# A change to a kernel

A Trainium2 kernel in raw Bass. Each change is traced through the code before it is run; then its result is given, and at the end why.

## The inputs

From the reference program:

~~~python
kernel_name = 'mk_pixart_seq_d4_seqx_r8_9d4382'
~~~

The reference program's inputs, by name, type and shape:

~~~text
x: float32 [16, 56, 128]
cond_1024: float32 [16, 128]
ctx_1024: float32 [16, 1500, 128]
L0_xcond_ln_gamma: float32 [128]
L0_xcond_ln_beta: float32 [128]
L0_xcond_Wq: float32 [128, 128]
L0_xcond_Wk: float32 [128, 128]
L0_xcond_Wv: float32 [128, 128]
L0_xcond_router_W: float32 [384, 3]
L0_xcond_router_b: float32 [3]
L0_xcond_e_w1: float32 [3, 384, 256]
L0_xcond_e_b1: float32 [3, 256]
L0_xcond_e_w2: float32 [3, 256, 128]
L0_xcond_e_b2: float32 [3, 128]
L0_xcond_gate_w1: float32 [384, 128]
L0_xcond_gate_b1: float32 [128]
L0_xcond_gate_w2: float32 [128, 128]
L0_xcond_gate_b2: float32 [128]
L0_xcond_out_w: float32 [128, 128]
L0_xcond_out_b: float32 [128]
L1_xcond_Wq: float32 [128, 128]
L1_xcond_bq: float32 [128]
L1_xcond_Wkv: float32 [128, 256]
L1_xcond_bkv: float32 [256]
L1_xcond_Wp: float32 [128, 128]
L1_xcond_bp: float32 [128]
L1_xcond_Wss_q: float32 [128, 256]
L1_xcond_bss_q: float32 [256]
L1_xcond_Wss_kv: float32 [128, 256]
L1_xcond_bss_kv: float32 [256]
L2_xcond_W_mod: float32 [128, 768]
L2_xcond_b_mod: float32 [768]
L2_xcond_W_qkv: float32 [128, 384]
L2_xcond_b_qkv: float32 [384]
L2_xcond_W_proj: float32 [128, 128]
L2_xcond_b_proj: float32 [128]
L2_xcond_W_qc: float32 [128, 128]
L2_xcond_b_qc: float32 [128]
L2_xcond_W_kvc: float32 [128, 256]
L2_xcond_b_kvc: float32 [256]
L2_xcond_W_cproj: float32 [128, 128]
L2_xcond_b_cproj: float32 [128]
L2_xcond_W_mlp1: float32 [128, 512]
L2_xcond_b_mlp1: float32 [512]
L2_xcond_W_mlp2: float32 [512, 128]
L2_xcond_b_mlp2: float32 [128]
L3_xcond_ln1_g: float32 [128]
L3_xcond_ln1_b: float32 [128]
L3_xcond_aff1_w: float32 [128, 256]
L3_xcond_aff1_b: float32 [256]
L3_xcond_ln2_g: float32 [128]
L3_xcond_ln2_b: float32 [128]
L3_xcond_aff2_w: float32 [128, 256]
L3_xcond_aff2_b: float32 [256]
L3_xcond_sa_qw: float32 [128, 128]
L3_xcond_sa_qb: float32 [128]
L3_xcond_sa_kw: float32 [128, 128]
L3_xcond_sa_kb: float32 [128]
L3_xcond_sa_vw: float32 [128, 128]
L3_xcond_sa_vb: float32 [128]
L3_xcond_sa_ow: float32 [128, 128]
L3_xcond_sa_ob: float32 [128]
L3_xcond_ca_qw: float32 [128, 128]
L3_xcond_ca_qb: float32 [128]
L3_xcond_ca_kw: float32 [128, 128]
L3_xcond_ca_kb: float32 [128]
L3_xcond_ca_vw: float32 [128, 128]
L3_xcond_ca_vb: float32 [128]
L3_xcond_ca_ow: float32 [128, 128]
L3_xcond_ca_ob: float32 [128]
L3_xcond_ffn_w1: float32 [128, 512]
L3_xcond_ffn_b1: float32 [512]
L3_xcond_ffn_w2: float32 [512, 128]
L3_xcond_ffn_b2: float32 [128]
~~~

## The kernel

This version passes the check below. Parts that the changes do not touch are left out, as marked.

~~~python
from collections import namedtuple
from contextlib import ExitStack
import concourse.bass as bass
from concourse import mybir
F32 = mybir.dt.float32
F16 = mybir.dt.float16
ALU = mybir.AluOpType
ACT = mybir.ActivationFunctionType
AX = mybir.AxisListType
B, T, D = 16, 56, 128
S = 1500
C = 12
KC = S // C
NT = 3
TC = C // NT
TK = S // NT
# ... lines 17 to 39 left out
CTX_BANK, MOD_BANK = 6, 5
CHAIN_BANK, SV_BANK, SELF_PV = 7, 6, D
CX_ROWS = ((0, 112), (112, KC))
LOADED = 16 * len(CX_ROWS)
HB = B // 2
# ... lines 45 to 80 left out
NM = 14
NORM = [("mean",), ("var",), ("spread",)]
def norm(k):
    return [(kind[0], k) for kind in NORM]
HIDDEN = [("hid", j) for j in range(DFF // D)]
QK = [("q", 0), ("k", 0)]
CHAINS = {
    ("entry", 1): norm(1) + [("cq", 0)],
    ("cross", 1): [("out", 0)] + norm(2) + QK,
    ("self", 2): [("out", 0)] + norm(3) + [("cq", 0)],
    ("cross", 2): [("out", 0)] + norm(4) + HIDDEN + [("ffn", 0)] + norm(5) + QK,
    ("self", 3): [("out", 0), ("cq", 0)],
    ("cross", 3): [("out", 0)] + norm(6) + HIDDEN + [("ffn", 0), ("rows", 0)],
# ... lines 94 to 99 left out
def chain_steps():
    steps, count = {}, dict(step_ready=0, step_done=0, step_done_act=0, step_fed=0, step_fed_act=0, step_root=0)
# ... lines 102 to 104 left out
    for stage, layer, u in CHAIN_ORDER:
        chain, was = [], None
        for kind, arg in CHAINS[stage, layer]:
# ... lines 108 to 110 left out
            elif kind in ("spread", "q") or kind == "out" or (kind, arg) == ("hid", 0) or (kind, layer) == ("cq", 1):
                fed = counted("step_fed")
            elif kind == "mean" and ((was == "out" and stage == "self") or (was == "ffn" and layer == 2)):
# ... lines 114 to 144 left out
def build(nc, x, cond, ctx, w, out, layers=4):
    with ExitStack() as stack:
        sems = {}
        def sem(name):
            if name not in sems:
                sems[name] = stack.enter_context(nc.semaphore(name))
            return sems[name]
        def sb(name, shape, dt=F32):
            return stack.enter_context(nc.sbuf_tensor(name, shape, dt))
        PS = stack.enter_context(nc.psum_tensor("PS", [128, 8, 512], F32))
        W = {}
# ... lines 156 to 158 left out
        for name in FIRST_WEIGHTS:
            W[name] = first_w[:, at:at + w[name].shape[1]].unsqueeze(1)
            at += w[name].shape[1]
        for name in WEIGHTS:
            if name not in FIRST_WEIGHTS:
                rows, cols = w[name].shape
                W[name] = sb(name, [128, rows // 128, cols])
        w1 = sb("w1", [128, E, 3, 2 * D])
        w2 = sb("w2", [128, E, 2, D])
# ... lines 168 to 190 left out
        to_dims = sb("to_dims", [128, 2, D])
        to_sums = sb("to_sums", [128, 2, D])
        parity = sb("parity", [PW, 2])
        pair_mask = sb("pair_mask", [PW, 2, D])
        eps = sb("eps", [128, 2])
        wkT = sb("wkT", [128, D])
        cond_sb = sb("cond_sb", [B, D])
        condT = sb("condT", [128, B])
        silu_t = sb("silu_t", [128, B])
        siluT = sb("siluT", [128, B])
        mod = sb("mod", [128, NM, B])
        X = sb("X", [128, R])
        A_first = sb("A_first", [128, 4, R])
# ... lines 204 to 210 stand in the diff
        cx0 += [v_sb[:, p, :, :, :].rearrange("p c r w -> p (c r w)")[:, 0:C * D].rearrange("p (c d) -> p c d", c=C)
                for p in range(2)]
        xrows = cxT[0:PW, 0:RT * D].rearrange("p (k d) -> p k d", k=RT)
        mean_all = sb("mean_all", [KC, B, C])
        var_all = sb("var_all", [KC, B, C])
        std_all = sb("std_all", [KC, B, C])
        rstd_all = sb("rstd_all", [KC, 2, B, C])
        stats = sb("stats", [KC, C, 6])
        aggr = sb("aggr", [KC, C, 2])
        norm_b = sb("norm_b", [KC, 2, 2, C])
        mod_b = sb("mod_b", [128, 2, 2])
        k_full = sb("k_full", [128, 2, S])
        k_hi = sb("k_hi", [128, S], F16)
        k_lo = sb("k_lo", [128, S], F16)
        k_st = sb("k_st", [128, 2, QUAD, S], F16)
# ... lines 226 to 229 left out
        k_dram = nc.dram_tensor("k_dram", [2 * QUAD, 2 * DH, len(PARTS), S], F16).ap()
        q_dram = nc.dram_tensor("q_dram", [2 * QUAD, 2 * DH, len(PARTS), B, PW], F16).ap()
# ... lines 232 to 237 left out
        probs = q_parts[0:KC, 0:RING * R].rearrange("p (n r) -> p n r", n=RING)
        q_split = sb("q_split", [128, 2, HB * PW], F16)
        qh, ql = [q_split[:, k, :].rearrange("p (b h t) -> p b h t", b=HB, h=2) for k in range(2)]
        qk_b = sb("qk_b", [128, 2, T])
        p0 = A_first[0:T, :, :].rearrange("p k r -> p (k r)")[:, 0:2 * S].rearrange("p (a s) -> p a s", a=2)
        pT0 = probs[0:KC, 0, 0:C * T]
# ... lines 244 to 251 left out
        v2_b = A[0][0:PW, 0:4 * D].rearrange("p (a s d) -> p a s d", a=2, s=2)
# ... lines 253 to 257 left out
        out_rows = [t[0:PW, 0:RT // 2 * D].rearrange("p (k d) -> p k d", d=D) for t in A[7:9]]
        s_mx = sb("s_mx", [T, NH])
        def ge(eng, name, value=1):
            if not (isinstance(value, int) and value <= 0):
                eng.wait_ge(sem(name), value)
# ... lines 263 to 267 left out
        def ahead(misc, steps, bank):
            for b, k in steps:
                misc((b, 0, b), k, bank)
# ... lines 271 to 299 left out
        def hspread(k, u):
            return mod[:, k, HB * u:HB * u + HB].unsqueeze(2).to_broadcast([128, HB, T])
        def by_batch(t):
            return t[:, :].rearrange("p (b t) -> p b t", b=B)
        def spread(k):
            return mod[:, k, :].unsqueeze(2).to_broadcast([128, B, T])
# ... lines 306 to 320 stand in the diff
            1: (W["L1_xcond_Wq"][:, 0, :], col("L1_xcond_bq")),
            2: (W["L2_xcond_W_qc"][:, 0, :], col("L2_xcond_b_qc")),
            3: (W["L3_xcond_ca_qw"][:, 0, :], col("L3_xcond_ca_qb")),
        }
        def cq_input(layer, u):
            return {1: hcols(A[4], u), 2: xh_h, 3: hcols(X, u)}[layer]
        SELF = {
            2: (0, [W["L2_xcond_W_qkv"][:, 0, k * D:(k + 1) * D] for k in range(3)],
                [col("L2_xcond_b_qkv", k) for k in range(3)],
                W["L2_xcond_W_proj"][:, 0, :], col("L2_xcond_b_proj")),
            3: (1, [W[f"L3_xcond_sa_{k}w"][:, 0, :] for k in "qkv"],
                [col(f"L3_xcond_sa_{k}b") for k in "qkv"],
                W["L3_xcond_sa_ow"][:, 0, :], col("L3_xcond_sa_ob")),
# ... lines 334 to 348 left out
        def _(sp):
            sp.dma_start(xrows[:, :, :], x.rearrange("b t d -> (b t) d").rearrange("(k p) d -> p k d", p=PW))\
              .then_inc(sem("x_loaded"), 16)
            sp.dma_start(cond_sb[:, :], cond).then_inc(sem("cond_loaded"), 16)
            vector_loads(sp, VECTORS[0::2], "vec_loaded")
            sp.dma_start(router_b[:, :], w["L0_xcond_router_b"].rearrange("(o e) -> o e", o=1).to_broadcast([128, E]))\
              .then_inc(sem("vec_loaded"), 16)
            def store_rows(u):
                ge(sp, *STEPS["cross", 3, u][-1].done)
                sp.dma_start(out.rearrange("b t d -> (b t) d")[u * HR:(u + 1) * HR].rearrange("(k p) d -> p k d", p=PW),
                             out_rows[u]).then_inc(sem("stored"), 16)
            for layer in range(layers):
                n0 = B * (layer - 1)
                def fetch(dst, b, signal):
                    rows = ctx[bass.ds(b, 1)].rearrange("o (p c) d -> (o p) c d", p=KC)
                    for lo, hi in CX_ROWS:
# ... lines 365 to 370 stand in the diff
                    else:
                        ge(sp, "cxT_ready", NT * (n0 + b - 1))
                    fetch(cx[:, p, :, :], b, f"cx_loaded{p}")
                def load0(b, r):
                    ge(sp, "ev_ready", b - 3)
                    ge(sp, "bn_done", b - 3)
                    fetch(cx0[r], b, f"cx0_loaded{r}")
                if layer == 0:
                    for b in range(4):
                        load0(b, b)
                    for name in WEIGHTS:
                        if name not in FIRST_WEIGHTS:
                            sp.dma_start(W[name][:, :, :], w[name].rearrange("(k p) n -> p k n", p=128))\
                              .then_inc(sem("w_loaded"), 16)
                    for e in range(E):
                        sp.dma_start(w1[:, e, :, :], w["L0_xcond_e_w1"][e].rearrange("(k p) n -> p k n", p=128))\
                          .then_inc(sem("w_loaded"), 16)
                        sp.dma_start(w2[:, e, :, :], w["L0_xcond_e_w2"][e].rearrange("(k p) n -> p k n", p=128))\
                          .then_inc(sem("w_loaded"), 16)
                    sp.wait_ge(sem("consts"), 7)
                    for a in range(2):
# ... lines 392 to 399 stand in the diff
                    n = n0 + b
                    ge_known(sp, (f"k_stacked{t}", STACKED * n), ("k_lo_done", NT * n + t + 1))
                    for j, part in enumerate(PARTS):
                        src = (k_hi, k_lo)[part]
                        sp.dma_start(k_dram[:, :, j, TK * t:TK * t + TK], src[:, TK * t:TK * t + TK])\
                          .then_inc(sem(f"k_out{t}"), 16)
                def k_in(batch, t):
                    b, i, p = batch
                    n = n0 + b
                    free = 0 if isinstance(b, int) and b < 2 else 2 * C * (n - 2) + 2 * TC * (t + 1)
                    ge_known(sp, ("scores_ready", free), (f"k_out{t}", WRITTEN * (n + 1)))
                    for a in range(2):
                        sp.dma_start(k_st[64 * a + 2:64 * a + ROWS, p, :, TK * t:TK * t + TK],
                                     k_dram[QUAD * a:QUAD * a + QUAD, :, :, TK * t:TK * t + TK]
                                     .rearrange("k d j s -> (d j) k s")).then_inc(sem(f"k_stacked{t}"), 16)
                def q_out(u):
                    ge(sp, "q_split", 2 * (layer - 1) + u + 1)
                    for j, part in enumerate(Q_PART_OF):
                        src = (qh, ql)[part]
                        sp.dma_start(q_dram[:, :, j, HB * u:HB * u + HB, :], src.rearrange("p b h t -> p b (h t)"))\
                          .then_inc(sem("q_out"), 16)
                def q_stack(u, rows=(0, 1)):
                    lo, hi = HB * u, HB * u + HB
                    sp.wait_ge(sem("q_out"), WRITTEN * (2 * (layer - 1) + u + 1))
                    for a in rows:
                        sp.dma_start(q_all[64 * a + 2:64 * a + ROWS, :, lo:hi, :].rearrange("p k b n -> p k (b n)"),
                                     q_dram[QUAD * a:QUAD * a + QUAD, :, :, lo:hi, :]
                                     .rearrange("k d j b n -> (d j) k (b n)")).then_inc(sem("q_stacked"), 16)
                def q_ready(u):
                    sp.wait_ge(sem("q_stacked"), STACKED * (2 * (layer - 1) + u + 1))
                def q_for(batch, dst, name):
                    b, i, p = batch
                    sp.dma_start(dst[0:64 + ROWS, p, :, :], q_all[0:64 + ROWS, :, bass.ds(b, 1), :].rearrange("p k o n -> p k (o n)"))\
                      .then_inc(sem(f"{name}{p}"), 16)
                def q_scores(batch):
                    ge(sp, "scores_ready", 2 * C * (n0 + batch[0] - 1))
                    q_for(batch, q_st, "q_loaded")
                def q_max(batch):
                    ge(sp, "max_ready", UNITS * (n0 + batch[0] - 1))
                    q_for(batch, q_mx, "q_mx_loaded")
# ... lines 440 to 446 stand in the diff
                    load((0, 0, 0))
                    load((1, 0, 1))
                    keys_first(0)
                    if layer == 1:
                        keys_first(1)
                    for p in range(2):
                        ge(sp, f"q_loaded{p}", 16 * HB * (layer - 1))
                        ge(sp, f"q_mx_loaded{p}", 16 * (HB - 1 + p) * (layer - 1))
# ... lines 455 to 461 left out
                def attend(batch, following, behind, third):
                    b, i, p = batch
                    if following:
                        if b:
                            k_in(following, 2)
                        q_scores(following)
                    if b == SPLIT_BATCH + 2:
# ... lines 469 to 476 stand in the diff
                        k_in(behind, 1)
                        k_out(behind, 2)
                    if b == SPLIT_BATCH:
                        q_out(1)
                    if b == SPLIT_BATCH + 1:
# ... lines 482 to 486 left out
            sp.wait_ge(sem("stored"), 32)
        @block.gpsimd
        def _(pool):
            pool.memset(ident[:, :], 0.0).then_inc(sem("ident_zero"), 1)
            pool.memset(mean_w[:, :], 1.0 / D).then_inc(sem("consts"), 1)
# ... lines 492 to 505 left out
            def qk_copy(b):
                if b > 1:
                    pool.wait_ge(sem("s0_ready"), NT * (b - 1))
                pool.tensor_copy(qk_b[:, b % 2, :], rows_of(A[5], b)).then_inc(sem("qk_copied"), 1)
# ... lines 510 to 531 left out
            def split_keys(layer, batch, t):
                b, i, p = batch
                n = B * (layer - 1) + b
                cols = slice(TK * t, TK * t + TK)
                ge_known(pool, ("k_full_done", NT * n + t + 1), (f"k_out{t}", WRITTEN * n))
                pool.tensor_copy(k_hi[:, cols], k_full[:, p, cols]).then_inc(sem("k_hi_done"), 1)
                ge_known(pool, ("k_hi_done", NT * n + t + 1))
                pool.tensor_tensor(k_lo[:, cols], k_full[:, p, cols], k_hi[:, cols], ALU.subtract)\
# ... lines 540 to 544 left out
            def cross_copies(layer, rest):
                cr = cross_of(layer)
                n0 = B * cr["n"]
                def copies(batch):
                    b, i, p = batch
                    if cr["norm"] is not None:
                        ge(pool, "cx_normed", n0 + b - 1)
                        pool.tensor_copy(norm_b[:, p, 0, :], mean_all[:, bass.ds(b, 1), :].rearrange("p o c -> p (o c)"))\
                            .then_inc(sem("norm_copied"), 1)
                        pool.tensor_copy(norm_b[:, p, 1, :],
                                         rstd_all[:, cr["norm"], bass.ds(b, 1), :].rearrange("p o c -> p (o c)"))\
                            .then_inc(sem("norm_copied"), 1)
                    if cr["mod"]:
                        ge(pool, "cxT_done", NT * (b - 1))
                        pool.tensor_copy(mod_b[:, p, :], mod[:, KV_SCALE:KV_SHIFT + 1, bass.ds(b, 1)]
                                         .rearrange("p k o -> p (k o)")).then_inc(sem("mod_copied"), 1)
                def normalise(batch):
                    b, i, p = batch
                    ge_known(pool, (f"cx_loaded{p}", LOADED * (B // 2 * (layer - 1) + i + 1)),
                             ("norm_copied", 2 * (n0 + b + 1)))
                    for c in range(C):
                        last = pool.tensor_scalar(cx[:, p, c, :], cx[:, p, c, :], norm_b[:, p, 0, c:c + 1],
                                                  norm_b[:, p, 1, c:c + 1], ALU.subtract, ALU.mult)
                    last.then_inc(sem("cx_normed"), 1)
                if not rest:
                    if layer == 1:
                        pool.wait_ge(sem("rstd_done"), 2)
                    if cr["norm"] is not None:
# ... lines 573 to 577 left out
                def attend(batch, following, behind, third):
                    if third and cr["norm"] is not None:
# ... lines 580 to 584 left out
                def first():
                    if cr["norm"] is not None:
# ... lines 587 to 606 left out
        def _(act):
            for name in FIRST_WEIGHTS:
                act.dma_start(W[name][:, :, :], w[name].rearrange("(k p) n -> p k n", p=128))\
# ... lines 610 to 619 left out
            act.wait_ge(sem("turned"), 1)
            for u in range(2):
                act.wait_ge(sem("ln_done"), u + 1)
                act.activation(halves(A[4])[:, u, :], halves(XH)[:, u, :], ACT.Identity, scale=col("L0_xcond_ln_gamma"),
                               bias=col("L0_xcond_ln_beta")).then_inc(sem("nx_done"), 1)
            act.wait_ge(sem("turned"), 2)
            act.activation(silu_t[:, :], condT[:, :], ACT.Tanh, scale=0.5).then_inc(sem("cond_tanh"), 1)
            def copy_ctx(b):
# ... lines 628 to 635 stand in the diff
                    act.wait_ge(sem("p0T_ready"), 2 * b + u + 1)
                    if u == 0:
                        ge(act, "ev_ready", b)
                    act.activation(pT0[:, u * 6 * T:(u + 1) * 6 * T], PS[0:KC, NT * (b % 2) + 1 + u, 0:6 * T], ACT.Copy)\
                       .then_inc(sem("p0T_done"), 1)
            def l0_exp(b):
                p = b % 2
                act.wait_ge(sem("neg0_done"), b + 1)
                act.activation(p0[:, p, :].rearrange("q (t k) -> q t k", t=NT), PS[0:T, 3 * p:3 * p + 3, 0:TK], ACT.Exp,
                               bias=neg0[:, p:p + 1], accum_out=sum0[:, p:p + 1]).then_inc(sem("p0_done"), 1)
            def copy_evidence(b):
                act.wait_ge(sem("ev_ready"), b + 1)
                act.activation(rows_of(A[6], b), PS[:, NT * (b % 2), 0:T], ACT.Copy).then_inc(sem("evT_done"), 1)
# ... lines 649 to 656 left out
            copy_evidence(B - 1)
            def preparation(layer):
                cr = cross_of(layer)
                n0 = B * cr["n"]
                def misc(batch, k, bank=MISC_BANK):
# ... lines 662 to 667 stand in the diff
                        if cr["mod"]:
                            if t == 0:
                                act.wait_ge(sem("mod_copied"), b + 1)
                            act.activation(dst, PS[:, bank, 0:TK], ACT.Identity, scale=mod_b[:, p, 0:1],
                                           bias=mod_b[:, p, 1:2]).then_inc(sem("cxT_done"), 1)
                        else:
                            act.activation(dst, PS[:, bank, 0:TK], ACT.Copy).then_inc(sem("cxT_done"), 1)
                    elif kind == "K":
                        act.wait_ge(sem("k_ready"), NT * n + t + 1)
                        ge(act, "k_lo_done", NT * (n - 2) + t + 1)
                        act.activation(k_full[:, p, TK * t:TK * t + TK], PS[:, bank, 0:TK], ACT.Identity, bias=cr["kb"])\
                           .then_inc(sem("k_full_done"), 1)
                    else:
                        act.wait_ge(sem("v_ready"), NT * n + t + 1)
                        act.activation(v_sb[:, p, TC * t:TC * t + TC, :, 0:2 * DH],
                                       PS[0:KC, bank, :].rearrange("p (c r d) -> p c r d", c=TC, r=NP), ACT.Copy)\
                           .then_inc(sem("v_done"), 1)
                return misc
            act.wait_ge(sem("stats_done"), B)
            for k in range(2):
                if k == 1:
                    act.wait_ge(sem("rstd_done"), 1)
                act.activation(std_all[:, :, :], var_all[:, :, :], ACT.Sqrt, bias=eps[0:KC, k:k + 1])\
                   .then_inc(sem("std_done"), 1)
            for e in range(E):
# ... lines 693 to 698 stand in the diff
                    ahead(misc1, AHEAD[3 * k:3 * k + 1], DENSE_BANK)
                act.wait_ge(sem("hid_ready"), k + 1)
                if k:
                    ge(act, "hid_done", k)
                act.activation(halves(A[7]), pair(1 + k % 2), ACT.Identity, bias=bias).then_inc(sem("hid_z"), 1)
# ... lines 704 to 709 left out
            def evacuate(step, bank):
                if step.kind == "var":
                    act.wait_ge(sem(step.ready[0]), step.ready[1])
                    act.activation(std8[:, 0, :], PS[0:PW, bank, 0:RT // 2], ACT.Ln,
# ... lines 714 to 716 left out
                elif step.kind == "hid":
                    act.wait_ge(sem(step.ready[0]), step.ready[1])
                    act.activation(hid_h[step.arg], PS[:, bank, 0:HR], ACT.Identity, bias=col(FFN[step.layer][1], step.arg))\
                       .then_inc(sem("step_done_act"), 1)
            def work_on(step):
# ... lines 722 to 724 left out
                elif (step.kind, step.arg) == HIDDEN[-1]:
# ... lines 726 to 728 left out
            def q_high(layer, u, h):
# ... lines 730 to 733 left out
                act.activation(qh[:, :, h, :], hbatch(cq_h), ACT.Copy, scale=mask[:, h:h + 1]).then_inc(sem("q_high"), 1)
            def cross(layer):
                cr = cross_of(layer)
                n0 = B * cr["n"]
                misc = preparation(layer)
                plan = CROSS_PLAN[layer]
                def shift_rows(batch):
                    b, i, p = batch
                    act.wait_ge(sem(f"q_loaded{p}"), 16 * (B // 2 * cr["n"] + i + 1))
                    act.wait_ge(sem("shift_ready"), n0 + b + 1)
                    act.activation(q_st[64:66, p, :, :], PS[64:66, MX_BANK, 0:QUAD * PW].rearrange("p (k n) -> p k n", k=QUAD),
                                   ACT.Copy).then_inc(sem("shift_done1"), 1)
                def attend(batch, following, behind, _):
                    b, i, p = batch
                    for c in range(C):
                        n = C * (n0 + b) + c
                        of_next, k = SLOT_MISC.get(c - 1, (False, None))
                        if k is not None and (following if of_next else behind):
# ... lines 752 to 755 left out
                        for u in range(2):
                            act.wait_ge(sem("scores_ready"), 2 * n + u + 1)
                            act.activation(probs[:, c % RING, u * HR:(u + 1) * HR],
                                           PS[0:KC, (2 * c + u) % SC_RING, 0:HR], ACT.Exp).then_inc(sem("exp_done"), 1)
# ... lines 760 to 763 left out
                    if C - 1 in SLOT_MISC and behind:
                        misc(behind, SLOT_MISC[C - 1][1])
# ... lines 766 to 768 left out
            def self_attention(layer):
# ... lines 770 to 776 left out
                def back(batch):
# ... lines 778 to 781 left out
                    act.activation(pT_b, PS[0:PW, 4, 0:NP * T], ACT.Copy).then_inc(sem("spT_done"), 1)
# ... lines 783 to 818 left out
        def _(pe):
            mm = pe.matmul
            def linear(dst, weights, rows, signal):
                for u in range(2):
                    for k, (wt, r) in enumerate(zip(weights, rows)):
                        last = mm(dst[:, u, :], wt, r(u), start=(k == 0), stop=(k == len(rows) - 1))
# ... lines 825 to 832 left out
            def norm_steps(k):
# ... lines 834 to 836 left out
                for u in range(2):
                    mm(pair(0)[:, u, :], mean_w[:, :], halves(X)[:, u, :], start=True, stop=True).then_inc(sem("ln_mean"), 1)
                for u in range(2):
                    pe.wait_ge(sem("ln_squared"), 2 * k + u + 1)
                    for j in range(RT // 2):
                        r = (RT // 2 * u + j) * PW
                        last = mm(PS[0:PW, 4 + u, j:j + 1], SQ[:, r:r + PW], mean_w[:, 0:1], start=True, stop=True)
                    last.then_inc(sem("ln_var"), 1)
                for u in range(2):
                    pe.wait_ge(sem("ln_rstd"), 2 * k + u + 1)
                    for j in range(RT // 2):
                        last = mm(PS[:, 2 + u, j * PW:(j + 1) * PW], rstd8[:, u, j:j + 1].to_broadcast([PW, 128]),
# ... lines 849 to 857 left out
            pe.transpose(PS[:, 7, 0:D], W["L0_xcond_Wk"][:, 0, :], ident[:, :]).then_inc(sem("wkT_ready"), 1)
            for u in range(2):
                pe.wait_ge(sem("nx_done"), u + 1)
                mm(pair(2)[:, u, :], W["L0_xcond_Wq"][:, 0, :], half_of(A[4])(u), start=True, stop=True)\
                    .then_inc(sem("q0_ready"), 1)
            pe.wait_ge(sem("turned"), 3)
            for u in range(2):
                pe.wait_ge(sem("q0_done"), u + 1)
                mm(pair(1)[:, u, :], wkT[:, :], half_of(A[5])(u), start=True, stop=True)\
                    .then_inc(sem("qk_ready"), 1)
            def modulations():
                pe.wait_ge(sem("silu_done"), 1)
                pe.wait_ge(sem("turned"), 2)
                pe.wait_ge(sem("turned"), 3)
                k = 0
                for name, m in MODS:
                    for j in range(m):
                        rhs = condT if name.startswith("L3") else siluT
                        last = mm(PS[:, MOD_BANK, k * B:(k + 1) * B], W[name][:, 0, j * D:(j + 1) * D], rhs[:, :],
# ... lines 877 to 879 left out
            def turn_ctx(b):
                r = b % 4
                pe.wait_ge(sem(f"cx0_loaded{r}"), LOADED * (b // 4 + 1))
                for t in range(NT):
                    n = NT * b + t
                    ge(pe, "cxT0_done", n - 1)
                    for c in range(TC):
                        last = pe.transpose(PS[:, CTX_BANK + n % 2, c * KC:(c + 1) * KC], cx0[r][:, TC * t + c, :],
                                            ident[0:KC, 0:KC])
                    last.then_inc(sem("cxT0_ready"), 1)
            def l0_scores(b):
                p = b % 2
                pe.wait_ge(sem("qk_copied"), b + 1)
                ge(pe, "evT_done", b - 1)
                if b == 1:
# ... lines 895 to 901 stand in the diff
                pe.wait_ge(sem("p0_done"), b + 1)
                pe.wait_ge(sem("diag0_done"), b + 1)
                for u in range(2):
                    for c in range(6):
                        k = 6 * u + c
                        last = mm(PS[0:KC, 3 * p + 1 + u, c * T:(c + 1) * T], p0[:, p, k * KC:(k + 1) * KC], diag0[:, p, :],
                                  start=True, stop=True)
                    last.then_inc(sem("p0T_ready"), 1)
            def l0_evidence(b):
                pe.wait_ge(sem("p0T_done"), 2 * (b + 1))
                for c in range(C):
                    last = mm(PS[:, NT * (b % 2), 0:T], cx0[b % 4][:, c, :], pT0[:, c * T:(c + 1) * T],
                              start=(c == 0), stop=(c == C - 1))
                last.then_inc(sem("ev_ready"), 1)
            def preparation(layer):
                cr = cross_of(layer)
                n0 = B * cr["n"]
                def misc(batch, k, bank=MISC_BANK, behind_step=None):
# ... lines 920 to 929 stand in the diff
                            pe.wait_ge(sem("k_full_done"), NT * n + wt + 1)
                        else:
# ... lines 932 to 954 stand in the diff
            turn_ctx(0)
            l0_scores(0)
            modulations()
            for b in range(B):
                if b:
# ... lines 960 to 968 left out
            linear(pair(0), [W["L0_xcond_Wv"][:, 0, :]], [half_of(A[6])], "evid_ready")
# ... lines 970 to 972 left out
            for e in range(E):
                rw = W["L0_xcond_router_W"]
                linear(pair(1 + e), [rw[:, k, e:e + 1].to_broadcast([128, 128]) for k in range(3)], comb, "router_ready")
            misc1 = preparation(1)
            for k in range(2 * E + 1):
                if k == 0:
                    pe.wait_ge(sem("router_logits"), 1)
                elif k == 1:
# ... lines 981 to 984 left out
                if k < 2 * E:
                    wts = [w1[:, k // 2, j, (k % 2) * D:(k % 2 + 1) * D] for j in range(3)]
                else:
                    wts = [W["L0_xcond_gate_w1"][:, j, :] for j in range(3)]
# ... lines 989 to 1001 left out
            if layers > 1:
                ge(pe, "v_done", 2 * NT - 1)
            linear(pair(0), [W["L0_xcond_gate_w2"][:, 0, :]], [half_of(OALL)], "gate_ready")
            pe.wait_ge(sem("expert_done"), E)
            linear(pair(3), [W["L0_xcond_out_w"][:, 0, :]], [half_of(A[6])], "delta_ready")
            def evacuated(layer, batch, k):
                kind, t = MISC[k]
                return {"T": "cxT_done", "K": "k_full_done", "V": "v_done"}[kind], NT * (B * (layer - 1) + batch[0]) + t + 1
            def multiply(step, bank):
                kind, layer, u = step.kind, step.layer, step.u
                f = FFN.get(layer)
                dst = PS[:, bank, 0:HR]
# ... lines 1014 to 1021 left out
                if kind == "out":
                    wt = cross_of(layer)["ow"] if step.stage == "cross" else SELF[layer][3]
                    last = mm(dst, wt, hcols(A[5], u), start=True, stop=True)
                elif kind == "mean":
                    last = mm(dst, mean_w[:, :], hcols(X, u), start=True, stop=True)
                elif kind == "var":
                    for j in range(RT // 2):
                        last = mm(PS[0:PW, bank, j:j + 1], sq_h[:, j * PW:(j + 1) * PW], mean_w[:, 0:1], start=True, stop=True)
                elif kind == "spread":
                    for j in range(RT // 2):
                        last = mm(PS[:, bank, j * PW:(j + 1) * PW], rstd8[:, u, j:j + 1].to_broadcast([PW, 128]),
                                  ident[0:PW, 0:PW], start=True, stop=True)
                elif kind == "hid":
                    last = mm(dst, W[f[0]][:, 0, step.arg * D:(step.arg + 1) * D], hcols(A[4], u), start=True, stop=True)
                elif kind == "ffn":
                    for j in range(4):
                        last = mm(dst, W[f[2]][:, j, :], hid_h[j], start=(j == 0), stop=(j == 3))
                elif kind == "q":
                    last = mm(dst, SELF[layer + 1][1][0], hcols(A[4], u), start=True, stop=True)
                elif kind == "k":
                    last = mm(dst, SELF[layer + 1][1][1], hcols(A[4], u), start=True, stop=True)
                elif kind == "cq":
                    last = mm(dst, CROSS_Q[layer][0], cq_input(layer, u), start=True, stop=True)
                else:
                    for j in range(RT // 2):
                        last = pe.transpose(PS[0:PW, bank, j * D:(j + 1) * D],
                                            X[:, u * HR + j * PW:u * HR + (j + 1) * PW], ident[:, :])
                last.then_inc(sem("step_ready"), 1)
            def cross(layer):
                cr = cross_of(layer)
                n0 = B * cr["n"]
# ... lines 1053 to 1055 left out
                pe.wait_ge(sem("v_done"), NT * (n0 + 2) - 1)
# ... lines 1057 to 1061 left out
                def unit(batch, u, joined=None):
                    b, i, p = batch
                    n = n0 + b
                    if joined is not None and u == 1:
                        pe.wait_ge(sem("attn_out"), PAIRS * cr["n"] + joined)
# ... lines 1067 to 1078 left out
                    mm(PS[0:PW, MX_BANK + u % MX_RING, 0:TK], q_mx[rows, p, k, :] if b else q_all[rows, k, 0, :],
                       k_st[64 * a:64 * a + ROWS, p, k, TK * t:TK * t + TK], start=True, stop=True)\
                        .then_inc(sem("max_ready"), 1)
                def shift(batch):
                    b, i, p = batch
                    pe.wait_ge(sem("split_done"), n0 + b + 1)
                    pe.wait_ge(sem("max_done"), UNITS * (n0 + b + 1))
                    for r in range(NP):
                        a, k = r // QUAD, r % QUAD
                        last = mm(PS[64 * a:64 * a + 2, MX_BANK, k * PW:k * PW + PW], msplit[:, r, :],
                                  ident16[0:PW, 0:PW], start=True, stop=True, skip_group_check=True)
                    last.then_inc(sem("shift_ready"), 1)
                def values(batch, c):
# ... lines 1092 to 1094 left out
                    if c % TC == 0:
                        pe.wait_ge(sem("v_done"), NT * (n0 + b) + c // TC + 1)
# ... lines 1097 to 1104 left out
                def join_pair(i, following):
                    pe.wait_ge(sem("attn_read"), n0 + 2 * i + 2)
                    if following:
                        pe.wait_ge(sem("max_done"), UNITS * (n0 + following[0] + 1) - 1)
# ... lines 1109 to 1113 left out
                def scores(batch, c):
                    b, i, p = batch
                    n = C * (n0 + b) + c
                    if c == 0:
                        pe.wait_ge(sem(f"q_loaded{p}"), 16 * (B // 2 * cr["n"] + i + 1))
                        pe.wait_ge(sem("shift_done"), n0 + b + 1)
                        pe.wait_ge(sem("shift_done1"), n0 + b + 1)
# ... lines 1121 to 1238 left out
        def _(dve):
# ... lines 1240 to 1260 left out
            dve.tensor_copy(vec[:, :], PS[:, 5, 0:nv]).then_inc(sem("turned"), 1)
            dve.wait_ge(sem("condT_ready"), 1)
            dve.tensor_copy(condT[:, :], PS[:, 6, 0:B]).then_inc(sem("turned"), 1)
            dve.wait_ge(sem("wkT_ready"), 1)
            dve.tensor_copy(wkT[:, :], PS[:, 7, 0:D]).then_inc(sem("turned"), 1)
# ... lines 1266 to 1270 left out
            dve.wait_ge(sem("turned"), 2)
# ... lines 1272 to 1306 left out
            dve.wait_ge(sem("turned"), 1)
# ... lines 1308 to 1313 left out
            def read_modulations():
# ... lines 1315 to 1318 left out
                for ga, be, ln in ((GAMMA_1, BETA_1, "L3_xcond_ln1"), (GAMMA_2, BETA_2, "L3_xcond_ln2")):
                    then(dve.scalar_tensor_tensor(out=mod[:, be, :], in0=mod[:, ga, :], scalar=col(ln + "_b"),
                                                  in1=mod[:, be, :], op0=ALU.mult, op1=ALU.add))
                    dve.tensor_scalar(mod[:, ga, :], mod[:, ga, :], col(ln + "_g"), None, ALU.mult).then_inc(sem("mod_done"), 1)
            def row_stats(b, chunks):
                r = b % 4
                dve.wait_ge(sem(f"cx0_loaded{r}"), LOADED * (b // 4 + 1))
# ... lines 1326 to 1329 left out
            def l0_max(b):
                p = b % 2
                for t in range(NT):
                    dve.wait_ge(sem("s0_ready"), NT * b + t + 1)
                    dve.tensor_reduce(max3[:, p, t:t + 1], PS[0:T, 3 * p + t, 0:TK], AX.X, ALU.max).then_inc(sem("max0"), 1)
# ... lines 1335 to 1483 left out
            def cross(layer):
                cr = cross_of(layer)
                n0 = B * cr["n"]
                plan = CROSS_PLAN[layer]
                def unit(batch, u):
                    b, i, p = batch
                    t, r = u // NP, QUAD * (u % 2) + u % NP // 2
                    dve.wait_ge(sem("max_ready"), UNITS * (n0 + b) + u + 1)
# ... lines 1492 to 1503 left out
                def shift_rows(batch):
                    b, i, p = batch
                    dve.wait_ge(sem(f"q_loaded{p}"), 16 * (B // 2 * cr["n"] + i + 1))
                    dve.wait_ge(sem("shift_ready"), n0 + b + 1)
                    dve.tensor_copy(q_st[0:2, p, :, :].rearrange("p k n -> p (k n)"), PS[0:2, MX_BANK, 0:QUAD * PW])\
                       .then_inc(sem("shift_done"), 1)
                def finish(batch):
                    b, i, p = batch
                    n = n0 + b
                    dve.wait_ge(sem("pv_done"), C * (n + 1))
# ... lines 1514 to 1633 left out
~~~

## The check

Each version is built for the chip and then run in the instruction-level simulator with its race detector on. The run must end, and the outputs must be finite and agree with the reference within bounds. A version can fail by a data race, a semaphore race, a deadlock, NaN or inf, wrong values, a read of memory that it has not written, or a refusal by the build. The simulator fills memory that was never written with NaN and refuses most reads of bytes that still belong to an earlier tile.

## Change 1, to the kernel above

~~~diff
--- before.py
+++ after.py
@@ -204,7 +204,11 @@
         A = [A_first[:, k, :] for k in range(4)] + [sb(f"A{i}", [128, R]) for i in range(4, 10)]
         CEN, SQ, XH = A[0], A[1], A[3]
         OALL = sb("OALL", [128, R])
-        cx = sb("cx", [KC, 2, C, D])
+        cx_rows = sb("cx", [128, 2, C, D])
+        cx = cx_rows[0:KC, :, :, :]
+        xT_dram = nc.dram_tensor("xT_dram", [B, 128, S], F32).ap()
+        def turned_ctx(p):
+            return cx_rows[:, p, :, :].rearrange("p c d -> p (c d)")[:, 0:S]
         cxT = sb("cxT", [128, S])
         v_sb = sb("v_sb", [KC, 2, C, NP, VW])
         cx0 = [cx[:, 0, :, :], cx[:, 1, :, :]]
@@ -306,15 +310,15 @@
         block = stack.enter_context(nc.Block())
         def cross_of(layer):
             if layer == 1:
-                return dict(n=0, norm=0, mod=True, kw=W["L1_xcond_Wkv"][:, 0, 0:D], vw=W["L1_xcond_Wkv"][:, 0, D:2 * D],
+                return dict(n=0, norm=0, mod=True, turned=False, kw=W["L1_xcond_Wkv"][:, 0, 0:D], vw=W["L1_xcond_Wkv"][:, 0, D:2 * D],
                             kb=col("L1_xcond_bkv", 0), vb=col("L1_xcond_bkv", 1),
                             ow=W["L1_xcond_Wp"][:, 0, :], ob=col("L1_xcond_bp"))
             if layer == 2:
-                return dict(n=1, norm=1, mod=False, kw=W["L2_xcond_W_kvc"][:, 0, 0:D],
+                return dict(n=1, norm=1, mod=False, turned=False, kw=W["L2_xcond_W_kvc"][:, 0, 0:D],
                             vw=W["L2_xcond_W_kvc"][:, 0, D:2 * D],
                             kb=col("L2_xcond_b_kvc", 0), vb=col("L2_xcond_b_kvc", 1),
                             ow=W["L2_xcond_W_cproj"][:, 0, :], ob=col("L2_xcond_b_cproj"))
-            return dict(n=2, norm=None, mod=False, kw=W["L3_xcond_ca_kw"][:, 0, :], vw=W["L3_xcond_ca_vw"][:, 0, :],
+            return dict(n=2, norm=None, mod=False, turned=True, kw=W["L3_xcond_ca_kw"][:, 0, :], vw=W["L3_xcond_ca_vw"][:, 0, :],
                         kb=col("L3_xcond_ca_kb"), vb=col("L3_xcond_ca_vb"),
                         ow=W["L3_xcond_ca_ow"][:, 0, :], ob=col("L3_xcond_ca_ob"))
         CROSS_Q = {
@@ -365,6 +369,13 @@
                         sp.dma_start(dst[lo:hi], rows[lo:hi]).then_inc(sem(signal), 16)
                 def load(batch):
                     b, i, p = batch
+                    if layer == 3:
+                        ge(sp, "cxT_ready", NT * min(n0, n0 + b - 1))
+                        ge(sp, "v_ready", NT * (n0 + b - 1))
+                        sp.wait_ge(sem("xT_kept"), 16 * B)
+                        for lo in (0, 64):
+                            sp.dma_start(turned_ctx(p)[lo:lo + 64], xT_dram[b, lo:lo + 64]).then_inc(sem(f"cx_loaded{p}"), 16)
+                        return
                     if layer == 1 and isinstance(b, int) and b < 2:
                         ge(sp, "ev_ready", B - 3 + b)
                         ge(sp, "bn_done", B - 3 + b)
@@ -392,8 +403,13 @@
                         for r in range(64 * a, 64 * a + 2):
                             sp.dma_start(k_st[r:r + 1, :, :, :].rearrange("o p k s -> o (p k) s"),
                                          ones_row.unsqueeze(1).to_broadcast([1, 2 * QUAD, S])).then_inc(sem("k_ones"), 16)
-                    for b in range(4, B):
-                        load0(b, b % 4)
+                    def keep(b):
+                        sp.wait_ge(sem("cxT0_done"), NT * (b + 1))
+                        sp.dma_start(xT_dram[b], k_full[:, b % 2, :]).then_inc(sem("xT_kept"), 16)
+                    for b in range(B):
+                        keep(b)
+                        if b and b + 3 < B:
+                            load0(b + 3, (b + 3) % 4)
                     continue
                 def k_out(batch, t):
                     b, i, p = batch
@@ -440,7 +456,8 @@
                 def keys_first(b):
                     for t in range(NT):
                         k_out((b, 0, b), t)
-                    load((b + 2, 1, b))
+                    if layer < 3 or b == 0:
+                        load((b + 2, 1, b))
                     for t in range(NT):
                         k_in((b, 0, b), t)
                 def first():
@@ -469,8 +486,10 @@
                         q_ready(1)
                     if behind:
                         q_max(behind)
-                        if b + 4 < B:
+                        if layer < 3 and b + 4 < B:
                             load((b + 4, i + 2, p))
+                        if layer == 3 and b + 3 < B:
+                            load((b + 3, (b + 3) // 2, 1 - p))
                         k_out(behind, 0)
                         k_in(behind, 0)
                         k_out(behind, 1)
@@ -628,8 +647,10 @@
                 for t in range(NT):
                     n = NT * b + t
                     act.wait_ge(sem("cxT0_ready"), n + 1)
-                    ge(act, "s0_ready", n - NT + 1)
-                    act.activation(cxT[:, TK * t:TK * t + TK], PS[:, CTX_BANK + n % 2, 0:TK], ACT.Copy)\
+                    ge(act, "s0_ready", n - 2 * NT + 1)
+                    if b > 1:
+                        ge(act, "xT_kept", 16 * (b - 1))
+                    act.activation(k_full[:, b % 2, TK * t:TK * t + TK], PS[:, CTX_BANK + n % 2, 0:TK], ACT.Copy)\
                        .then_inc(sem("cxT0_done"), 1)
             def copy_probs(b):
                 for u in range(2):
@@ -662,6 +683,8 @@
                     b, i, p = batch
                     n = n0 + b
                     kind, t = MISC[k]
+                    if kind == "T" and cr["turned"]:
+                        return
                     if kind == "T":
                         act.wait_ge(sem("cxT_ready"), NT * n + t + 1)
                         dst = cxT[:, TK * t:TK * t + TK]
@@ -693,6 +716,7 @@
                 act.wait_ge(sem("router_shifted"), e + 1)
                 act.activation(A[e][:, :], A[e][:, :], ACT.Exp).then_inc(sem("router_exp"), 1)
             misc1 = preparation(1)
+            act.wait_ge(sem("xT_kept"), 16 * B)
             for k in range(2 * E + 1):
                 bias = col("L0_xcond_e_b1", k) if k < 2 * E else col("L0_xcond_gate_b1")
                 if layers > 1:
@@ -895,7 +919,7 @@
                     pe.wait_ge(sem("mod_done"), 1)
                 for t in range(NT):
                     pe.wait_ge(sem("cxT0_done"), NT * b + t + 1)
-                    mm(PS[0:T, 3 * p + t, 0:TK], qk_b[:, p, :], cxT[:, TK * t:TK * t + TK], start=True, stop=True)\
+                    mm(PS[0:T, 3 * p + t, 0:TK], qk_b[:, p, :], k_full[:, p, TK * t:TK * t + TK], start=True, stop=True)\
                         .then_inc(sem("s0_ready"), 1)
             def turn_probs(b):
                 p = b % 2
@@ -920,10 +944,16 @@
                     b, i, p = batch
                     n = n0 + b
                     kind, t = MISC[k]
+                    if kind == "T" and cr["turned"]:
+                        return
+                    source = turned_ctx(p) if cr["turned"] else cxT
                     if behind_step:
                         pe.wait_ge(sem(behind_step.done[0]), behind_step.done[1])
                     if k == 0:
                         ge(pe, "v_done", NT * n)
+                    elif cr["turned"] and k == NT:
+                        ge(pe, "v_done", NT * n)
+                        pe.wait_ge(sem(f"cx_loaded{p}"), LOADED * (B // 2 * cr["n"] + i + 1))
                     else:
                         was, wt = MISC[k - 1]
                         if was == "K":
@@ -932,23 +962,22 @@
                             ge(pe, {"T": "cxT_done", "V": "v_done"}[was], NT * n + wt + 1)
                     if kind == "T":
                         if t == 0:
-                            if cr["norm"] is None:
-                                pe.wait_ge(sem(f"cx_loaded{p}"), LOADED * (B // 2 * cr["n"] + i + 1))
-                            else:
-                                pe.wait_ge(sem("cx_normed"), n + 1)
+                            pe.wait_ge(sem("cx_normed"), n + 1)
                         for c in range(TC):
                             last = pe.transpose(PS[:, bank, c * KC:(c + 1) * KC], cx[:, p, TC * t + c, :],
                                                 ident[0:KC, 0:KC])
                         last.then_inc(sem("cxT_ready"), 1)
                     elif kind == "K":
-                        pe.wait_ge(sem("cxT_done"), NT * n + t + 1)
-                        mm(PS[:, bank, 0:TK], cr["kw"], cxT[:, TK * t:TK * t + TK], start=True, stop=True)\
+                        if not cr["turned"]:
+                            pe.wait_ge(sem("cxT_done"), NT * n + t + 1)
+                        mm(PS[:, bank, 0:TK], cr["kw"], source[:, TK * t:TK * t + TK], start=True, stop=True)\
                             .then_inc(sem("k_ready"), 1)
                     else:
-                        pe.wait_ge(sem("cxT_done"), NT * n + t + 1)
+                        if not cr["turned"]:
+                            pe.wait_ge(sem("cxT_done"), NT * n + t + 1)
                         for c in range(TC):
                             k0 = (TC * t + c) * KC
-                            last = mm(PS[0:KC, bank, c * D:(c + 1) * D], cxT[:, k0:k0 + KC], cr["vw"],
+                            last = mm(PS[0:KC, bank, c * D:(c + 1) * D], source[:, k0:k0 + KC], cr["vw"],
                                       start=True, stop=True)
                         last.then_inc(sem("v_ready"), 1)
                 return misc
~~~

### Trace

1. The hunks in diff order:
   - `cx` becomes a view `cx_rows[0:KC]` of a 128-partition tensor. `xT_dram` [B,128,S] and `turned_ctx(p)` are new.
   - `cross_of` gains `turned`, true only for layer 3.
   - SP `load` gets a layer 3 branch with waits on `cxT_ready`, `v_ready` and `xT_kept`, and two 64-row DMAs.
   - SP layer 0 gets `keep(b)`, interleaved with `load0`. One semaphore, `xT_kept`, takes +16 per batch.
   - `keys_first` and `attend` get new load places in layer 3.
   - ACT `copy_ctx` writes `k_full[:, b % 2]` instead of `cxT`, with waits on `s0_ready` and `xT_kept`.
   - ACT `misc` skips T in layer 3, and a wait `xT_kept >= 16 * B` precedes the expert loop.
   - PE `l0_scores` reads `k_full`. PE `misc` skips T and takes K and V from `turned_ctx`.

2. Shapes and space. `turned_ctx(p)` flattens C*D = 12*128 = 1536 and keeps 1500 columns, equal to S. Going from 125 to 128 partitions takes no more bytes per partition. Two loads of 64 rows at 16 each give 32 = `LOADED`, so the old count still fits. Chunk c sits at columns c*KC both in `k_full` and in the old `cxT`, so `k0 = (TC*t+c)*KC` reads the same rows. Layer 3 has `norm=None` and `mod=False`, so the raw transposed context is the right data. The matmul operands are fp32 SBUF slices starting at partition 0. Nothing is refused here.

3. Does `k_full` in layer 0 collide with later writers? ACT writes it for keys in `misc1`, after `act.wait_ge(sem("xT_kept"), 16 * B)`. All 16 keeps have been issued by then and the count is the full total, so that wait is exact. The PE reads for scores precede the softmax and evidence work that ACT has already consumed. Other aliases of `k_full` could stand in lines left out; none is printed.

4. Slot reuse in `copy_ctx`. For b=2, t=0, n=6: `ge(act, "s0_ready", 6-6+1=1)` means that score tile 0 of batch 0 is done, so the PE reader of those columns is covered. The DMA reader is `keep(0)`, which reads all of slot 0. ACT waits `xT_kept >= 16*(2-1) = 16` and takes that as the end of `keep(0)`.

5. Can another increment meet that wait? `keep(1)` adds to the same semaphore. It is issued once `cxT0_done >= 6`, which ACT reaches at the end of batch 1. For b=1 ACT takes no `xT_kept` wait, because of `if b > 1`. SP goes from `keep(0)` straight to `keep(1)`, because `if b and ...` is false at b=0. So `keep(1)` can be issued while `keep(0)` is in flight, before or while ACT waits for 16.

6. Do the two DMAs finish in order because both come from SP? The Trainium skill's page on DMA says completion is not FIFO per issuing engine. It also says that two in-flight DMAs sharing a semaphore let a wait for 16·(k+1) pass early, and asks for one semaphore per in-flight slot. Here up to 16 engines each post +1, so 16 can be made of some increments from `keep(0)` and some from `keep(1)`. ACT would then overwrite `k_full[:, 0]` while `keep(0)` still reads it.

7. Does a middle trip close it? For b=8 ACT waits 16*7=112, meaning keeps 0..6. `keep(7)` needs `cxT0_done >= 24`, reached when batch 7's copy ends. That copy waited only for 96, keeps 0..5. Between `keep(6)` and `keep(7)` SP runs `load0(9)`, which waits `ev_ready >= 6` and `bn_done >= 6`. Neither names a DMA store. Keeps 6 and 7 can both be open when ACT tests 112. The same holds at b=15, where the target is 224 and `keep(14)` can be open beside `keep(13)`. No line closes it.

8. Do the existing streams do the same? `cx0_loaded{r}` has four names, `cx_loaded{p}` two, and `k_out{t}` and `k_stacked{t}` three, with reissues gated by consumers of the previous fill. The printed stream that shares `q_out` waits for a full group before the next group is issued. `xT_kept` is the exception: a partial count is awaited while a later DMA is open.

9. Layer 0 progress. `keep(0)`, `keep(1)`, `load0(4)` with `ev_ready >= 1`; batch 4 is not needed until after batch 1. `load0(15)` follows `keep(12)`. No cycle appears.

10. Layer 3 loads, n0=32. Batch 0 waits `cxT_ready >= 93` and `v_ready >= 93`, covering n=30, the last user of slot 0. Batch 1 waits 96 and 96. Batch 2, in `keys_first(0)`, waits `v_ready >= 99`, which is V of batch 0, and PE prepares that before its units (`v_done` for NT*(n0+2)-1). In `attend(b)`, `load(b+3)` waits V through batch b+1 and fills slot 1-p. The last is b=12, loading 15. Its increments go to `cx_loaded{1-p}` after the previous fill was used. These waits are sound.

11. PE `misc` in layer 3. At `k == NT` it waits `v_done >= NT*n` and `cx_loaded{p}`; later K and V tiles keep the wait on the previous evacuation. V reads the same slot after that wait.

12. A second question: `evacuated` still maps T to `cxT_done`. In layer 3 for batch 0 it asks for at least 97, while skipped T steps leave the count at 96. If a chain step waits on a T, PE stops for ever. The caller is in lines left out, so this stays open.

13. Weighing. The certain flaw on printed lines is the shared `xT_kept`: ACT's partial wait from b=2 on can be met by increments of `keep(b-2)` and `keep(b-1)` together. It is met in layer 0, ahead of any layer 3 stall. The forecast is a semaphore race report on `xT_kept`, with a possible layer 3 deadlock behind it. The remaining doubt is whether the detector treats the two SP transfers as ordered.

Verdict before the run: it fails with a semaphore race (chance of passing: 17 in 100).

### Result

The version failed with a semaphore race.

~~~text
SemaphoreRace: Activation (I-4073) waits for semaphore $111 xT_kept >= 16, which can be met by SP (I-118) (incremented it to 16) and also by SP (I-120) (incremented it to 32): on hardware the wait may pass after either.
~~~

## Trying a fix

Steps 5 and 6 found this. In the message, $111 `xT_kept` >= 16 is ACT's batch 2 wait; SP's I-118 and I-120 agree with `keep(0)` and `keep(1)`. Each `k_full` slot needs its own count, including in both full-total waits.

~~~diff
--- before.py
+++ after.py
@@ -373,5 +373,6 @@
                         ge(sp, "cxT_ready", NT * min(n0, n0 + b - 1))
                         ge(sp, "v_ready", NT * (n0 + b - 1))
-                        sp.wait_ge(sem("xT_kept"), 16 * B)
+                        for r in range(2):
+                            sp.wait_ge(sem(f"xT_kept{r}"), 16 * (B // 2))
                         for lo in (0, 64):
                             sp.dma_start(turned_ctx(p)[lo:lo + 64], xT_dram[b, lo:lo + 64]).then_inc(sem(f"cx_loaded{p}"), 16)
@@ -406,5 +407,5 @@
                     def keep(b):
                         sp.wait_ge(sem("cxT0_done"), NT * (b + 1))
-                        sp.dma_start(xT_dram[b], k_full[:, b % 2, :]).then_inc(sem("xT_kept"), 16)
+                        sp.dma_start(xT_dram[b], k_full[:, b % 2, :]).then_inc(sem(f"xT_kept{b % 2}"), 16)
                     for b in range(B):
                         keep(b)
@@ -650,5 +651,5 @@
                     ge(act, "s0_ready", n - 2 * NT + 1)
                     if b > 1:
-                        ge(act, "xT_kept", 16 * (b - 1))
+                        ge(act, f"xT_kept{b % 2}", 16 * (b // 2))
                     act.activation(k_full[:, b % 2, TK * t:TK * t + TK], PS[:, CTX_BANK + n % 2, 0:TK], ACT.Copy)\
                        .then_inc(sem("cxT0_done"), 1)
@@ -717,5 +718,6 @@
                 act.activation(A[e][:, :], A[e][:, :], ACT.Exp).then_inc(sem("router_exp"), 1)
             misc1 = preparation(1)
-            act.wait_ge(sem("xT_kept"), 16 * B)
+            for r in range(2):
+                act.wait_ge(sem(f"xT_kept{r}"), 16 * (B // 2))
             for k in range(2 * E + 1):
                 bias = col("L0_xcond_e_b1", k) if k < 2 * E else col("L0_xcond_gate_b1")
~~~

Batch b waits 16 * (b // 2), exactly the keeps of its slot through b - 2. The next increment there, `keep(b)`, follows `cxT0_done` of batch b, which follows that wait. Both slots end at 128, the total awaited by ACT and layer 3. One more semaphore is used. The remaining risk is a hidden layer 3 fault: `evacuated` may ask for a skipped T, or left-out lines may reuse a bank behind one. Chance of passing: 72 in 100.

The patched version passed the check.

The run confirms that the patched version ends with right values and without a race (it was not run on a chip). The patch cures the fault: `keep(b)` in one slot and `keep(b + 1)` in the other can still be in flight together. It gives up no part of the change and costs one more semaphore name. The forecast's layer 3 risk rested on left-out lines and did not appear.

## Why change 1 failed

The deciding rule is in the Trainium skill's page on DMA: only a DMA's full increment says that its data has landed, and two DMAs in flight on one semaphore can fill each other's count.

Before the change no printed DMA read the buffer that `copy_ctx` wrote. It wrote `cxT`, and `ge(act, "s0_ready", n - NT + 1)` held it behind the PE's score matmuls.

A chip could meet the fault: ACT could overwrite slot 0 while `keep(0)` still reads it, leaving wrong context in `xT_dram` for layer 3 (not run).

The trace in hindsight. The trace's verdict before the run was right, and steps 5 and 6 decided it. The later counts in step 7 recount correctly: 112 at b=8 covers keeps 0..6, and 224 at b=15 covers keeps 0..13.

The first run settles step 13's doubt, since the detector does not treat the two SP transfers as ordered. Step 12 left a layer 3 stall open (97 asked, 96 reached), resting on a left-out caller. The patched version leaves `evacuated` alone and ends, so that stall does not occur in the checked run. Steps 3 and 11 lean on left-out lines for other aliases of `k_full` and the order of `MISC`; the patched version's pass shows no fault there.

To carry over. When several DMAs signal one semaphore and a wait counts only some of them, check that every increment the wait did not count is ordered after the wait or after the increments that it counted. Where neither holds, give each in-flight slot its own semaphore, or make the issuer wait for the counted DMAs to finish before it issues the next one.
